# A change to a kernel

A Trainium2 kernel in raw Bass. Each change is traced through the code before it is run; then its result is given, and at the end why.

## The inputs

The reference program's inputs, by name, type and shape:

~~~text
x: float32 [4, 512, 512]
ctx_2048: float32 [4, 512, 512]
L0_ffn_attn_norm_w: float32 [512]
L0_ffn_q_w: float32 [2048, 512]
L0_ffn_k_w: float32 [512, 512]
L0_ffn_v_w: float32 [512, 512]
L0_ffn_o_w: float32 [512, 2048]
L0_ffn_q_norm_w: float32 [128]
L0_ffn_k_norm_w: float32 [128]
L0_ffn_ffn_norm_w: float32 [512]
L0_ffn_gate_w: float32 [8, 512]
L0_ffn_wg: float32 [8, 352, 512]
L0_ffn_wu: float32 [8, 352, 512]
L0_ffn_wd: float32 [8, 512, 352]
~~~

## The kernel

This version passes the check below. Parts that the changes do not touch are left out, as marked.

~~~python
import concourse.bass as bass
from concourse import mybir
from contextlib import ExitStack
F32 = mybir.dt.float32
F32R = mybir.dt.float32r
BF16 = mybir.dt.bfloat16
U32 = mybir.dt.uint32
I32 = mybir.dt.int32
ALU = mybir.AluOpType
ACT = mybir.ActivationFunctionType
AX = mybir.AxisListType
B, S, D = 4, 512, 512
P = 128
NT = B * S // P
TT = S // P
KC = D // P
HD = 128
HQ, HKV = 16, 4
G = HQ // HKV
# ... lines 20 to 24 left out
RSQRT_MAGIC = float(0x5F3759DF)
# ... lines 26 to 39 left out
    def chain(self, ins):
        self.done(ins)
        self.wait()
# ... lines 43 to 138 left out
RING_E = 2
# ... lines 140 to 143 left out
RING_W = 3
# ... lines 145 to 174 left out
def mixer(nc, x, ctxT, w_attn, wqkvo, wexp, wx_dram, qn, kn, cos, sin, w_ffn, gate_d, ident_d, mask_d, dispf_d, ident, logits, wcolf, extra, last_acc,
          x2_saved, hid_added, f_in, shifted, exped, weighed, extra_saved, row_dram, out):
    with ExitStack() as ctx:
        def sb(name, shape, dt=F32):
            return ctx.enter_context(nc.sbuf_tensor(name, shape, dt))
        def sem(name):
            return ctx.enter_context(nc.semaphore(name))
        NCH, QKV = 10, 6
        R = G * HD + HD
# ... lines 184 to 192 left out
        r2, hms = sb("r2", [P, NT]), sb("hms", [P, NT])
        acc = [last_acc] + [sb(f"acc{i}", [P, TT, D]) for i in range(1, RING_X)]
        w = [sb(f"w_{n}", [P, NCH, CH], F32R) for n in ("hi", "lo")]
# ... lines 196 to 198 left out
        hT = [sb(f"hT_{n}", [P, KC, S], F32R) for n in ("hi", "lo")]
        rot = [sb(f"rot{i}", [P, R]) for i in range(2)]
        r = sb("r", [P, TT, R])
        qT = [sb(f"qT_{n}", [P, G, S], F32R) for n in ("hi", "lo")]
        kT = [[sb(f"kT{i}_{n}", [P, S], F32R) for n in ("hi", "lo")] for i in range(2)]
# ... lines 204 to 206 left out
        aT = [sb(f"aT_{n}", [P, RING_A, S], F32R) for n in ("hi", "lo")]
        ssum, rn = sb("ssum", [P, TT, G + 1]), sb("rn", [P, TT, G + 1])
        n1, n2, n15 = (sb(n, [P, TT * (G + 1)]) for n in ("n1", "n2", "n15"))
        nscale = [sb(f"nscale{i}", [P, TT, G]) for i in range(2)]
        bias, total, rtotal = sb("bias", [P, G * TT]), sb("total", [P, G * TT]), sb("rtotal", [P, G * TT])
        NB = KC * TT
        cb = sb("cb", [P, KC, S])
        camax, camaxall, cinv, cscale = (sb(n, [P, NB]) for n in ("camax", "camaxall", "cinv", "cscale"))
# ... lines 215 to 231 left out
        bank = [ctx.enter_context(nc.psum_tensor(f"bank{i}", [P, S], F32)) for i in range(8)]
        AUX, SC, PT, PV = 2, 3, 5, 7
        TR = (PT, PT + 1, AUX, PT, AUX)
        FIRST_T, FIRST_P = (PT, PT + 1, AUX, PV), (0, 1, SC, SC + 1)
        const_in, table_in, table_step = sem("const_in"), sem("table_in"), sem("table_step")
        stage_in = [sem(f"stage_in{i}") for i in range(RING_W)]
        wq_in, wkv_in, wo_in = ([sem(f"{n}{i}") for i in range(2)] for n in ("wq_in", "wkv_in", "wo_in"))
        q_saved, kv_saved, o_saved = ([sem(f"{n}{i}") for i in range(2)] for n in ("q_saved", "kv_saved", "o_saved"))
        ehi_saved, elo_saved = [sem(f"ehi_saved{i}") for i in range(RING_E)], [sem(f"elo_saved{i}") for i in range(RING_W)]
# ... lines 241 to 244 left out
        q_rotated, kv_rotated, rope_added, k_ready = sem("q_rotated"), sem("kv_rotated"), sem("rope_added"), sem("k_ready")
        qk_tr, qk_hi, qk_lo = sem("qk_tr"), sem("qk_hi"), sem("qk_lo")
        scored, biased, exp_done, inverted = sem("scored"), sem("biased"), sem("exp_done"), sem("inverted")
        prob_ready, prob3_ready, norm_seed, norm_done, pool_own = (sem(n) for n in ("prob_ready", "prob3_ready", "norm_seed", "norm_done", "pool_own"))
# ... lines 249 to 252 left out
        camax_done, callmax_done, cinv_ready, cv_ready, cr_ready, cd_ready = (sem(n) for n in (
            "camax_done", "callmax_done", "cinv_ready", "cv_ready", "cr_ready", "cd_ready"))
        norm1_ready, xhat_ready, ainv_ready, xv_ready, xr_ready, xd_ready = (sem(n) for n in (
            "norm1_ready", "xhat_ready", "ainv_ready", "xv_ready", "xr_ready", "xd_ready"))
        xt_done, xT_ready, xp_done, x1_ready, norm2_ready, r2_ready = (sem(n) for n in (
# ... lines 258 to 287 left out
        def _(sp):
# ... lines 289 to 296 left out
            def load_ctx(f):
                if f:
                    sp.wait_ge(xp_done, TT * f)
                for k in range(KC):
                    sp.dma_start(cb[:, k, :], ctxT[f, k * P:(k + 1) * P, :]).then_inc(c_in[k], 16)
            def load_raw(n):
                kind, j, c = RAW[n]
                if n >= RING_W:
                    old, oj, oc = RAW[n - RING_W]
                    if old == "q":
                        sp.wait_ge(wqkv_lo, QKV * oj + oc + 1)
                    else:
                        sp.wait_ge(wo_lo, G * oj + oc + 1)
                sp.dma_start(stage[n % RING_W], wqkvo[j, c if kind == "q" else QKV + c, :, :]).then_inc(stage_in[n % RING_W], 16)
            def load_exp(m):
                n = NRAW + m
                if m < RING_W:
                    sp.wait_ge(wo_lo, NIT - RING_W + m + 1)
                else:
                    sp.wait_ge(elo_saved[n % RING_W], 16 * ((m - RING_W) // RING_W + 1))
                e, (at, cols, _) = m // len(PIECES), PIECES[m % len(PIECES)]
                sp.dma_start(stage[n % RING_W][:, 0:cols], wexp[e, :, at:at + cols]).then_inc(stage_in[n % RING_W], 16)
            def save_exp(m):
# ... lines 320 to 323 left out
                sp.dma_start(wx_dram[e, 1, :, at:at + cols], stage[(NRAW + m) % RING_W][:, 0:cols]).then_inc(elo_saved[(NRAW + m) % RING_W], 16)
            def save_split(g, lo, hi, saved):
                for i in range(2):
                    sp.dma_start(ws_dram[g, i, :, lo * CH:hi * CH], (wqkv(g, i) if hi <= QKV else w[i])[:, lo:hi, :].rearrange("p c n -> p (c n)").bitcast(F32)).then_inc(saved[i], 16)
            def load_split(g, lo, hi, saved, landed):
                for i in range(2):
                    sp.wait_ge(saved[i], 16 * HKV if lo >= QKV else 16 * (HKV - 1))
                    if g == 0 and hi <= QKV:
                        sp.wait_ge(first_saved[i], 32)
                    sp.dma_start(w[i][:, lo:hi, :].rearrange("p c n -> p (c n)").bitcast(F32), ws_dram[g, i, :, lo * CH:hi * CH]).then_inc(landed[i], 16)
# ... lines 334 to 336 left out
            def load_kv(j):
                sp.wait_ge(projkv, TT * j)
                load_split(j % HKV, KC, QKV, kv_saved, wkv_in)
            def load_o(j):
                sp.wait_ge(o_done, TT * j)
                load_split(j % HKV, QKV, NCH, o_saved, wo_in)
            def save_qkv(j):
                sp.wait_ge(wqkv_lo, QKV * (j + 1))
                save_split(j, 0, KC, q_saved if j else first_saved)
                save_split(j, KC, QKV, kv_saved if j else first_saved)
            def save_o(j):
                sp.wait_ge(wo_lo, G * (j + 1))
                save_split(j, QKV, NCH, o_saved)
# ... lines 350 to 356 left out
            load_x(0)
            load_ctx(0)
            for n in range(RING_W):
                load_raw(n)
            for dst, src in ((mask_sb[:, :], mask_d), (wcolf[:, :], w_ffn), (gate[:, :, :], gate_d)):
# ... lines 362 to 369 stand in the diff
            save_qkv(0)
            for it in range(NIT):
                b, g = divmod(it, HKV)
                if it + 1 < HKV:
                    save_qkv(it + 1)
                if g == 0 and 1 <= b and b + 1 < B:
                    load_x(b + 1)
                if it == 0:
                    for n in range(12, 18):
                        load_raw(n)
                if it == 1:
                    for n in range(18, 25):
                        load_raw(n)
                    save_o(0)
                    for n in range(25, 28):
                        load_raw(n)
                if 2 <= it <= HKV:
                    for n in range(28 + G * (it - 2), 28 + G * (it - 1)):
                        load_raw(n)
                if g == HKV - 1 and b:
                    save_x2(b - 1)
                for h in range(G):
                    for place in range(1, 4):
                        for kind, m in units(it, h, place):
                            if kind == "ew":
                                save_exp(m)
                                if m + RING_W < NPIECE:
# ... lines 397 to 409 left out
                if it == NIT - 2:
                    sp.wait_ge(xp_done, NT)
                    sp.dma_start(cb[:, 3, 0:NF * E], dispf_d[:, E * NT:E * NT + NF * E]).then_inc(f_in, 16)
# ... lines 413 to 422 left out
            for i in range(RING_W):
                sp.wait_ge(elo_saved[i], 16 * ((NPIECE - (i - NRAW) % RING_W + RING_W - 1) // RING_W))
        @block.gpsimd
        def _(pool):
# ... lines 427 to 433 left out
            def add_rope(j, t):
                if j == 0:
                    pool.wait_ge(kv_rotated, t + 1)
                    nc.gpsimd.tensor_tensor(r[:, t, G * HD:R], r[:, t, G * HD:R], rot[t % 2][:, G * HD:R], ALU.add).then_inc(rope_added, 1)
                    return
                pool.wait_ge(kv_rotated, TT * j + t + 1)
                nc.gpsimd.tensor_tensor(r[:, t, :], r[:, t, :], rot[t % 2][:, :], ALU.add).then_inc(rope_added, 1)
            def add_first(t):
                pool.wait_ge(q_rotated, t + 1)
                nc.gpsimd.tensor_tensor(r[:, t, 0:G * HD], r[:, t, 0:G * HD], rot[t % 2][:, 0:G * HD], ALU.add).then_inc(first_added, 1)
            def newton(j):
                own = Steps(pool, pool_own, 1 + NEWTON_STEPS * (j - 1))
                y, half = rn[:, :, :].rearrange("p t h -> p (t h)"), ssum[:, :, :].rearrange("p t h -> p (t h)")
                pool.wait_ge(norm_seed, j + 1)
                for i in range(3):
                    own.chain(nc.gpsimd.tensor_tensor(n1[:, :], y, y, ALU.mult))
                    own.chain(nc.gpsimd.tensor_tensor(n2[:, :], n1[:, :], half, ALU.mult))
                    own.chain(nc.gpsimd.tensor_tensor(n1[:, :], n15[:, :], n2[:, :], ALU.subtract))
                    if i < 2:
                        own.chain(nc.gpsimd.tensor_tensor(y, y, n1[:, :], ALU.mult))
                nc.gpsimd.tensor_tensor(y, y, n1[:, :], ALU.mult).then_inc(norm_done, 1)
                assert own.n == NEWTON_STEPS
            def normalise(it, h, q):
                pool.wait_ge(inverted, 16 * it + 4 * h + q + 1)
                p = prob[(G * it + h) % (LAG + 1)][:, P_AT[q]:P_AT[q] + KEYS[q]]
                nc.gpsimd.tensor_tensor(p, p, rtotal[:, 4 * h + q:4 * h + q + 1].broadcast_to([P, KEYS[q]]), ALU.mult).then_inc(prob_ready, 1)
            def tables():
                pool.wait_ge(table_in, 16 * 3)
                pool.wait_ge(const_in, 16 * 6)
                pool.wait_ge(cr_ready, KC)
# ... lines 464 to 466 left out
                for n in "qk":
                    nc.gpsimd.tensor_tensor(wneg[n], zero, hrow[n][:, H:HD], ALU.subtract).then_inc(table_step, 1)
                pool.wait_ge(table_step, 3)
                c3, s3 = cos_sb.rearrange("p (t h) -> p t h", h=H), sin_sb.rearrange("p (t h) -> p t h", h=H)
                for n in "qk":
                    for a in range(2):
                        sl = slice(a * H, (a + 1) * H)
                        other = hrow[n][:, 0:H] if a else wneg[n]
# ... lines 475 to 485 stand in the diff
                if g == 1 and b:
                    add_hidden(b - 1)
                for h in range(G):
                    normalise(it, h, 0)
                    normalise(it, h, 1)
# ... lines 491 to 499 left out
        def _(pe):
            def transposes_x(f, t, after=None):
                n = TT * f + t
                pe.wait_ge(xd_ready, n + 1)
                if f and t in (0, 3):
                    pe.wait_ge(qk_lo, (G + 1) * (HKV * (f - 1) + (2 if t == 0 else 3)))
                if f and t:
                    pe.wait_ge(x1_ready, n)
                for k in range(KC):
                    last = nc.tensor.transpose(tr_bank(f, t)[:, k * P:(k + 1) * P], (xw[t % 2] if f else first_rows[t])[:, k * P:(k + 1) * P], ident[:, :])
                last.then_inc(xt_done, 1)
            def product_x(f, t):
                n = TT * f + t
                pe.wait_ge(xT_ready, n + 1)
                pe.wait_ge(cd_ready, KC * (f + 1))
                for k in range(KC):
                    last = nc.tensor.matmul(bank[AUX][:, :], xT[:, k, :], cb[:, k, :], start=(k == 0), stop=(k == KC - 1))
                last.then_inc(xp_done, 1)
            def first_maxima():
                pe.wait_ge(camax_done, KC)
# ... lines 520 to 534 stand in the diff
                pe.wait_ge(x1_ready, TT * (f + 1))
                if f and t:
                    pe.wait_ge(hlo_ready, n)
                for k in range(KC):
                    last = nc.tensor.transpose(tr_bank(f, t)[:, k * P:(k + 1) * P], acc[f % RING_X][:, t, k * P:(k + 1) * P], ident[:, :])
                last.then_inc(ht_done, 1)
            def transposes_r(rb, t):
# ... lines 542 to 546 left out
                for k in range(KC):
                    last = nc.tensor.transpose(bank[AUX][:, k * P:(k + 1) * P], acc[rb % RING_X][:, t, k * P:(k + 1) * P], ident[:, :])
                last.then_inc(rt_done, 1)
            def last_transposes(t):
# ... lines 551 to 554 left out
                for k in range(KC):
                    last = nc.tensor.transpose(bank[AUX + t][:, k * P:(k + 1) * P], acc[(B - 1) % RING_X][:, t, k * P:(k + 1) * P], ident[:, :])
                last.then_inc(rt_done, 1)
            def last_route(t):
# ... lines 559 to 561 left out
                for k in range(KC):
                    last = nc.tensor.matmul(bank[PV][:, t * E:(t + 1) * E], r[:, t, k * P:(k + 1) * P], gate[:, k, :], start=(k == 0), stop=(k == KC - 1))
                last.then_inc(rl_done, 1)
            def route(rb, t):
                pe.wait_ge(tok_ready, TT * rb + t + 1)
                pe.wait_ge(gate_ready, 1)
                for k in range(KC):
                    last = nc.tensor.matmul(bank[AUX][:, 0:E], xT[:, k, :], gate[:, k, :], start=(k == 0), stop=(k == KC - 1))
                last.then_inc(rl_done, 1)
            def project(j, t, kv):
                b = j // HKV
                if j == 0:
                    pe.wait_ge(hlo_ready, t + 1)
                elif t == 0 and not kv:
                    pe.wait_ge(hlo_ready, TT * (b + 1))
                if t == 0 and j < HKV:
                    pe.wait_ge(wqkv_lo, QKV * j + (QKV if kv else KC))
                elif t == 0:
                    for i in range(2):
                        pe.wait_ge(wkv_in[i] if kv else wq_in[i], 16 * (j - HKV + 1))
# ... lines 582 to 588 stand in the diff
                    for n, (a, c) in enumerate(SPLITS):
                        last = nc.tensor.matmul(o, hT[a][:, k, t * P:(t + 1) * P], wkv(j, c, k) if kv else wq(j, c, k),
                                                start=(k == 0 and n == 0), stop=(k == KC - 1 and n == 2))
                last.then_inc(projkv if kv else projq, 1)
            def transpose_qk(j, i):
                it = j - 1
                if i == 1 and j == 0:
                    pe.wait_ge(first_added, TT)
                if i == 0:
                    pe.wait_ge(k_ready, j + 1)
                    need(pe, pt_copied, 16 * it + 4 * (G - LAG))
                if i == 2 and j:
                    b, g = divmod(it, HKV)
                    if g == 1 and b + 1 < B:
                        pe.wait_ge(x1_ready, TT * (b + 1) + 3)
                    if g == 2 and b + 1 < B:
                        pe.wait_ge(hlo_ready, TT * (b + 2))
                    if g == HKV - 1 and b:
                        pe.wait_ge(lg_ready, TT * b)
                if i >= 2:
                    need(pe, qk_lo, (G + 1) * j + {2: 0, 3: 1, 4: 3}[i])
                at = G * HD if i == 0 else (i - 1) * HD
                for t in range(TT):
                    last = nc.tensor.transpose(bank[TR[i]][:, t * P:(t + 1) * P], r[:, t, at:at + HD], ident[:, :])
                last.then_inc(qk_tr, 1)
# ... lines 614 to 630 left out
            def values(s, j):
# ... lines 632 to 637 left out
                nc.tensor.matmul(bank[PV][:, j * P:S], v[it % (LAG + 1)][:, j, :], pT[:, PT_AT[j]:PT_AT[j] + QS[j]],
                                 start=(j == 0), stop=(j == TT - 1)).then_inc(pv_step, 1)
            def output(o, t):
# ... lines 641 to 650 left out
                need(pe, o_added, TT * o + t - 1)
                for h in range(G):
                    for n, (a, c) in enumerate(SPLITS):
                        last = nc.tensor.matmul(bank[t % 2][:, :], aT[a][:, (G * o + h) % RING_A, t * P:(t + 1) * P], wo(c, h),
                                                start=(h == 0 and n == 0), stop=(h == G - 1 and n == 2))
# ... lines 656 to 671 stand in the diff
                work = {"q": lambda t: project(it + 1, t, False), "kv": lambda t: project(it + 1, t, True), "o": lambda t: output(it - 1, t),
                        "t": lambda i: transpose_qk(it + 1, i), "u": lambda i: transpose_qk(it, i),
                        "xt": lambda t: transposes_x(b + 1, t), "xp": lambda t: product_x(b + 1, t), "ht": lambda t: transposes_h(b + 1, t),
                        "rt": lambda t: transposes_r(b - 1, t), "rl": lambda t: route(b - 1, t)}
                def fill(h, place):
# ... lines 677 to 720 left out
        def _(act):
# ... lines 722 to 736 left out
            def dequantise_rows(f, t):
                act.wait_ge(xr_ready, TT * f + t + 1)
                row, back = (xw[t % 2], ascale[t % 2]) if f else (first_rows[t], ascale_all[:, t, :])
                for k in range(KC):
                    sl = slice(k * P, (k + 1) * P)
                    last = nc.scalar.activation(row[:, sl], row[:, sl], ACT.Copy, scale=back[:, k:k + 1])
                last.then_inc(xd_ready, 1)
            def copy_xT(f, t):
                n = TT * f + t
                act.wait_ge(xt_done, n + 1)
                if f:
                    act.wait_ge(xp_done, n)
                need(act, rl_done, TT * (f - 2))
                nc.scalar.activation(xT[:, :, :].rearrange("p k n -> p (k n)") if f else r[:, t, 0:D], tr_bank(f, t)[:, :], ACT.Copy).then_inc(xT_ready, 1)
            def scale_ctx(f, k):
                act.wait_ge(cinv_ready, f + 1)
                for n in range(TT):
                    sl = slice(n * P, (n + 1) * P)
                    last = nc.scalar.activation(cb[:, k, sl], cb[:, k, sl], ACT.Copy, scale=cinv[:, k * TT + n:k * TT + n + 1])
                last.then_inc(cv_ready, 1)
            def dequantise_ctx(f, k):
                act.wait_ge(cr_ready, KC * f + k + 1)
                for n in range(TT):
                    sl = slice(n * P, (n + 1) * P)
                    last = nc.scalar.activation(cb[:, k, sl], cb[:, k, sl], ACT.Copy, scale=cscale[:, k * TT + n:k * TT + n + 1])
                last.then_inc(cd_ready, 1)
# ... lines 763 to 770 left out
            def hi_qkv(j, c):
                n = RAW.index(("q", j, c))
                act.wait_ge(stage_in[n % RING_W], 16 * (n // RING_W + 1))
                if j >= 2:
                    act.wait_ge(projq if c < KC else projkv, TT * j)
                    act.wait_ge(q_saved[0] if c < KC else kv_saved[0], 16 * (j - 1))
                for sl, scale_w in pieces(c):
                    last = nc.scalar.activation(wqkv(j, 0)[:, c, sl], stage[n % RING_W][:, sl], ACT.Copy, scale=scale_w)
                last.then_inc(wqkv_hi, 1)
            def hi_o(j, c):
                n = RAW.index(("o", j, c))
                act.wait_ge(stage_in[n % RING_W], 16 * (n // RING_W + 1))
                need(act, o_done, TT * j)
                need(act, o_saved[0], 16 * j)
                nc.scalar.activation(w[0][:, QKV + c, :], stage[n % RING_W], ACT.Copy).then_inc(wo_hi, 1)
            def hi_exp(m):
                n, (_, cols, k) = NRAW + m, PIECES[m % len(PIECES)]
                act.wait_ge(stage_in[n % RING_W], 16 * (n // RING_W + 1))
# ... lines 789 to 804 left out
            def last_copy(t):
                act.wait_ge(rt_done, NT - TT + t + 1)
                act.wait_ge(qk_tr, (G + 1) * NIT)
                nc.scalar.activation(r[:, t, 0:D], bank[AUX + t][:, :], ACT.Copy).then_inc(tok_ready, 1)
            def copy_tok(rb, t):
# ... lines 810 to 812 left out
                nc.scalar.activation(xT[:, :, :], bank[AUX][:, :].rearrange("p (k n) -> p k n", n=P), ACT.Copy).then_inc(tok_ready, 1)
            def square_q(j, t):
                act.wait_ge(projq, TT * j + t + 1)
                if j:
                    act.wait_ge(rope_added, TT * j + t - 1)
# ... lines 818 to 823 left out
            def square_kv(j, t):
                b = j // HKV
                act.wait_ge(projkv, TT * j + t + 1)
                if t == 0:
                    act.wait_ge(r2_ready, b + 1)
                if j == 0:
                    need(act, rope_added, t - 1)
                nc.scalar.activation(v[j % (LAG + 1)][:, t, :], kv_bank(j, t)[:, HD:2 * HD], ACT.Copy, scale=r2[:, b * TT + t:b * TT + t + 1])
                nc.scalar.activation(rot[t % 2][:, G * HD:R], kv_bank(j, t)[:, 0:HD], ACT.Square, accum_out=ssum[:, t, G:G + 1]).then_inc(kv_squared, 1)
# ... lines 833 to 837 left out
            def copy_p(s, j):
                act.wait_ge(pt_tr, 4 * s + j + 1)
                need(act, pv_step, 4 * s + j - 3)
                nc.scalar.activation(pT[:, PT_AT[j]:PT_AT[j] + QS[j]], bank[PT + j % 2][:, 0:QS[j]], ACT.Copy).then_inc(pt_copied, 1)
            def hi_attn(s):
# ... lines 843 to 847 left out
                nc.scalar.activation(aT[0][:, s % RING_A, :], bank[PV][:, :], ACT.Copy).then_inc(at_hi, 1)
            def hi_qk(j, i):
                act.wait_ge(qk_tr, (G + 1) * j + i + 1)
                o = kT[j % 2][0][:, :] if i == 0 else qT[0][:, i - 1, :]
                nc.scalar.activation(o, bank[TR[i]][:, :], ACT.Copy).then_inc(qk_hi, 1)
            for dst, src in ((ident[:, :], ident_d), (wcol[:, :], w_attn), (cos_sb, cos), (sin_sb, sin),
                             (hrow["q"], qn.rearrange("(a d) -> a d", a=1).broadcast_to([P, HD])),
                             (hrow["k"], kn.rearrange("(a d) -> a d", a=1).broadcast_to([P, HD]))):
                act.dma_start(dst, src).then_inc(const_in, 16)
            for t in range(TT):
# ... lines 858 to 893 stand in the diff
                work = {"q": lambda t: square_q(it + 1, t), "kv": lambda t: square_kv(it + 1, t),
                        "t": lambda i: hi_qk(it + 1, i), "u": lambda i: hi_qk(it, i),
                        "xh": lambda t: normalised(b + 1, t), "xv": lambda t: scale_rows(b + 1, t), "xd": lambda t: dequantise_rows(b + 1, t),
                        "xt": lambda t: copy_xT(b + 1, t), "cv": lambda k: scale_ctx(b + 1, k), "cd": lambda k: dequantise_ctx(b + 1, k),
                        "yh": lambda t: hidden(b + 1, t), "ht": lambda t: hi_h(b + 1, t),
                        "rs": lambda t: square_rows(b - 1, t), "rt": lambda t: copy_tok(b - 1, t),
                        "wq": lambda c: hi_qkv(it + 2, c), "wo": lambda c: hi_o(it - 1, c), "ew": hi_exp}
# ... lines 901 to 937 left out
        def _(dve):
# ... lines 939 to 967 left out
            def first_ctx_maxima(k):
                dve.wait_ge(c_in[k], 16)
                nc.vector.tensor_reduce(camax[:, k * TT:(k + 1) * TT], cb[:, k, :].rearrange("p (n d) -> p n d", d=P), AX.X, ALU.max,
                                        apply_absolute_value=True).then_inc(camax_done, 1)
            def first_spread():
                dve.wait_ge(cm_turned, 1)
                nc.vector.tensor_reduce(cmx[:, :], bank[PV][0:NB, 0:P], AX.X, ALU.max).then_inc(cm_row, 1)
                dve.wait_ge(cm_row, 1)
                nc.vector.tensor_copy(cmb[:, :], cmx[:, :].broadcast_to([NB, P])).then_inc(cm_spread, 1)
            def round_fp8(z):
                own.chain(nc.vector.tensor_scalar(xm[:, :].bitcast(U32), z.bitcast(U32), EXPONENT_BITS, None, ALU.bitwise_and))
                own.chain(nc.vector.tensor_scalar(xm[:, :], xm[:, :], FP8_LEAST_NORMAL, None, ALU.max))
                own.chain(nc.vector.scalar_tensor_tensor(z, xm[:, :], FP8_ROUND, z, ALU.mult, ALU.add))
                return nc.vector.scalar_tensor_tensor(z, xm[:, :], FP8_ROUND, z, ALU.mult, ALU.subtract)
            def round_rows(f, t):
                n = TT * f + t
                dve.wait_ge(xv_ready, n + 1)
# ... lines 985 to 990 stand in the diff
                    dve.wait_ge(c_in[k], 16 * (f + 1))
                nc.vector.tensor_reduce(camax[:, :], cb[:, :, :].rearrange("p c (n k) -> p (c n) k", k=P), AX.X, ALU.max,
                                        apply_absolute_value=True).then_inc(camax_done, KC)
            def ctx_scales(f):
                if f:
                    dve.wait_ge(callmax_done, f)
                    dve.wait_ge(cd_ready, KC * f)
                else:
                    dve.wait_ge(cm_back, 1)
                own.chain(nc.vector.tensor_scalar(camax[:, :], camaxall[:, :] if f else bank[PV][:, P:P + NB], 1e-6, None, ALU.max))
                own.chain(nc.vector.reciprocal(cinv[:, :], camax[:, :]))
                own.chain(nc.vector.tensor_scalar(cscale[:, :], camax[:, :], -1.0 / FP8_MAX, None, ALU.mult))
                nc.vector.tensor_scalar(cinv[:, :], cinv[:, :], FP8_MAX, None, ALU.mult).then_inc(cinv_ready, 1)
            def round_ctx(f, k):
# ... lines 1005 to 1011 stand in the diff
                a = acc[f % RING_X][:, t, :]
                dve.wait_ge(xp_done, n + 1)
                nc.vector.tensor_tensor(a, (bank[AUX] if f else bank[FIRST_P[t]])[:, :], a, ALU.add).then_inc(x1_ready, 1)
                dve.wait_ge(x1_ready, n + 1)
                own.done(nc.vector.bn_stats(stats2[:, t, :], a))
# ... lines 1017 to 1028 left out
            def hidden_norm(f):
                rows = slice(f * TT, (f + 1) * TT)
                own.done(nc.vector.tensor_scalar(hms[:, rows], ms[:, :], 0.5e-6, None, ALU.mult))
                rsqrt(nc, own.chain, r2[:, rows], ms[:, :], t1[:, :], t2[:, :])
                dve.sem_inc(r2_ready, 1)
# ... lines 1034 to 1038 left out
            def lo_qkv(j, c):
                n = RAW.index(("q", j, c))
                dve.wait_ge(wqkv_hi, QKV * j + c + 1)
                if j >= 2:
                    dve.wait_ge(q_saved[1] if c < KC else kv_saved[1], 16 * (j - 1))
                for sl, scale_w in pieces(c):
                    last = nc.vector.scalar_tensor_tensor(wqkv(j, 1)[:, c, sl], stage[n % RING_W][:, sl], scale_w, wqkv(j, 0)[:, c, sl].bitcast(F32),
                                                          ALU.mult, ALU.subtract)
                last.then_inc(wqkv_lo, 1)
# ... lines 1048 to 1053 left out
            def lo_exp(m):
                n, (_, cols, k) = NRAW + m, PIECES[m % len(PIECES)]
                dve.wait_ge(exp_hi, m + 1)
                o, i, hi = raw[n % RING_W][:, 0:cols], stage[n % RING_W][:, 0:cols], ehi[m % RING_E][:, 0:cols].bitcast(F32)
                if k is None:
                    nc.vector.tensor_tensor(o, i, hi, ALU.subtract).then_inc(exp_lo, 1)
                else:
                    nc.vector.scalar_tensor_tensor(o, i, wcolf[:, k:k + 1], hi, ALU.mult, ALU.subtract).then_inc(exp_lo, 1)
            def route_norm(rb):
# ... lines 1063 to 1066 left out
                dve.sem_inc(rms_ready, 1)
            def keep_logits(rb, t):
                n = TT * rb + t
                dve.wait_ge(rl_done, n + 1)
                nc.vector.tensor_scalar(logits[:, n, :], bank[AUX][:, 0:E], extra[:, n, 0:1], None, ALU.mult).then_inc(lg_ready, 1)
            def rotate(j, t, kv):
                n, at, heads, name = (kv_bank(j, t)[:, 0:HD], G * HD, 1, "k") if kv else (q_bank(j, t)[:, :], 0, G, "q")
                src = n.rearrange("p (h d) -> p h d", h=heads)
                if kv:
                    dve.wait_ge(kv_squared, TT * j + t + 1)
                    if j == 0:
                        need(dve, rope_added, t - 1)
                else:
                    dve.wait_ge(q_squared, TT * j + t + 1)
                    if j:
                        dve.wait_ge(rope_added, TT * j + t - 1)
# ... lines 1083 to 1086 left out
                o = r[:, t, at:at + heads * HD].rearrange("p (h d) -> p h d", h=heads)
                o2 = rot[t % 2][:, at:at + heads * HD].rearrange("p (h d) -> p h d", h=heads)
                c, s = tab[name, "c"][:, t, :], tab[name, "s"][:, t, :]
                nc.vector.tensor_tensor(o, src, c.unsqueeze(1).broadcast_to([P, heads, HD]), ALU.mult)
                nc.vector.tensor_tensor(o2[:, :, 0:H], src[:, :, H:HD], s[:, 0:H].unsqueeze(1).broadcast_to([P, heads, H]), ALU.mult)
                last = nc.vector.tensor_tensor(o2[:, :, H:HD], src[:, :, 0:H], s[:, H:HD].unsqueeze(1).broadcast_to([P, heads, H]), ALU.mult)
                last.then_inc(kv_rotated if kv else q_rotated, 1)
            def rest_kv(j, t):
                rotate(j, t, True)
            def start_norms(j):
                b = j // HKV
                flat, u = ssum[:, :, :].rearrange("p t h -> p (t h)"), n1[:, :]
                own.chain(nc.vector.scalar_tensor_tensor(ssum[:, :, :], ssum[:, :, :], 0.5 / HD,
                                                         hms[:, b * TT:(b + 1) * TT].unsqueeze(2).broadcast_to([P, TT, G + 1]), ALU.mult, ALU.add))
# ... lines 1101 to 1113 stand in the diff
                dve.wait_ge(rope_added, TT * (j + 1))
                k = r[:, :, G * HD:R]
                nc.vector.tensor_tensor(k, k, rn[:, :, G:G + 1].broadcast_to([P, TT, HD]), ALU.mult).then_inc(k_ready, 1)
                own.chain(nc.vector.tensor_scalar(nscale[j % 2][:, :, :], rn[:, :, 0:G], -HD ** -0.5, None, ALU.mult))
            def maxima(it, h, q):
                n = 4 * h + q
                dve.wait_ge(scored, 16 * it + n + 1)
                nc.vector.tensor_scalar(prob[(G * it + h) % (LAG + 1)][:, P_AT[q]:P_AT[q] + KEYS[q]], bank[SC + q % 2][:, 0:KEYS[q]], nscale[it % 2][:, q, h:h + 1], None,
# ... lines 1122 to 1130 left out
            def lo_attn(s):
# ... lines 1132 to 1134 left out
                nc.vector.tensor_tensor(aT[1][:, s % RING_A, :], bank[PV][:, :], aT[0][:, s % RING_A, :].bitcast(F32), ALU.subtract).then_inc(at_lo, 1)
            def lo_qk(j, i):
                dve.wait_ge(qk_hi, (G + 1) * j + i + 1)
                hi, lo = (kT[j % 2][0][:, :], kT[j % 2][1][:, :]) if i == 0 else (qT[0][:, i - 1, :], qT[1][:, i - 1, :])
                nc.vector.tensor_tensor(lo, bank[TR[i]][:, :], hi.bitcast(F32), ALU.subtract).then_inc(qk_lo, 1)
            def add_output(o, t):
                dve.wait_ge(o_done, TT * o + t + 1)
                a = acc[o // HKV % RING_X][:, t, :]
                nc.vector.tensor_tensor(a, bank[t % 2][:, :], a, ALU.add).then_inc(o_added, 1)
# ... lines 1144 to 1147 left out
            for t in range(TT):
                first_row_maxima(t)
                if t + 1 < TT:
                    first_ctx_maxima(t + 1)
            own.wait()
# ... lines 1153 to 1186 stand in the diff
            for it in range(NIT):
                b, g = divmod(it, HKV)
                work = {"q": lambda t: rotate(it + 1, t, False), "kv": lambda t: rest_kv(it + 1, t), "o": lambda t: add_output(it - 1, t),
                        "t": lambda i: lo_qk(it + 1, i), "u": lambda i: lo_qk(it, i),
                        "n": lambda _: start_norms(it + 1), "m": lambda _: apply_norms(it + 1),
                        "xb": lambda t: rows_stats(b + 1, t), "xn": lambda _: rows_norm(b + 1), "xa": lambda t: row_scales(b + 1, t),
                        "xr": lambda t: round_rows(b + 1, t), "cm": lambda _: ctx_maxima(b + 1), "cs": lambda _: ctx_scales(b + 1),
                        "cr": lambda k: round_ctx(b + 1, k), "xp": lambda t: add_product(b + 1, t), "yn": lambda _: sum_norm(b + 1),
                        "yr": lambda _: hidden_norm(b + 1), "ht": lambda t: lo_h(b + 1, t),
                        "rn": lambda _: route_norm(b - 1), "rl": lambda t: keep_logits(b - 1, t),
                        "wq": lambda c: lo_qkv(it + 2, c), "wo": lambda c: lo_o(it - 1, c), "ew": lo_exp}
# ... lines 1198 to 1216 left out
            def part_shift():
                dve.wait_ge(xp_done, NT)
# ... lines 1219 to 1251 left out
            nc.vector.tensor_tensor(logits[:, NT - TT:NT, :], bank[PV][:, 0:TT * E].rearrange("p (t e) -> p t e", e=E),
                                    rms[:, NT - TT:NT].unsqueeze(2).broadcast_to([P, TT, E]), ALU.mult).then_inc(lg_ready, TT)
# ... lines 1254 to 1262 left out
def moe(nc, dispf_d, disph_d, load_expert, we, gu_in, dn_in, ident, logits, idg, ids, first, second, eoff, eneed, ecum, extra, xg, x_in, last_acc,
        x2_saved, hid_added, f_in, shifted, exped, weighed, extra_saved, row_dram, out):
    with ExitStack() as ctx:
        def sb(name, shape, dt=F32):
            return ctx.enter_context(nc.sbuf_tensor(name, shape, dt))
        def sem(name):
            return ctx.enter_context(nc.semaphore(name))
        half, ws = [sb(f"half{i}", [P, 1]) for i in range(2)], [sb(f"ws{i}", [P, 1]) for i in range(2)]
        xT = [[sb(f"xT{i}_{n}", [P, KC, P], F32R) for i in range(2)] for n in ("hi", "lo")]
        sg = [sb(f"sg{i}", [P, I]) for i in range(2)]
        h = [sb(f"hh{i}", [P, IP]) for i in range(2)]
        hT = [[sb(f"hT2_{i}_{n}", [P, IC, P], F32R) for i in range(2)] for n in ("hi", "lo")]
# ... lines 1275 to 1281 left out
        xtr_done, xT_ready, up_done, silu_done, h_ready = (sem(n) for n in ("xtr_done", "xT_ready", "eup_done", "esilu_done", "h_ready"))
# ... lines 1283 to 1285 left out
        JT = 2 * NT
# ... lines 1287 to 1295 left out
        sl, hi = sb("sl", [P, JT]), sb("hi", [P, JT])
# ... lines 1297 to 1318 left out
        def _(sp):
            def landed(e, down):
                sp.wait_ge((dn_in if down else gu_in)[e % RING_WE], 32 * (e // RING_WE + 1))
                sp.sem_inc(dn_ready if down else gu_ready, 1)
# ... lines 1323 to 1330 left out
            sp.sem_inc(up_done, 1)
            sp.sem_inc(down_done, 1)
# ... lines 1333 to 1351 left out
        def _(pool):
# ... lines 1353 to 1368 left out
            def other_rows(i):
# ... lines 1370 to 1374 left out
                pool.sem_inc(out_free, 1)
# ... lines 1376 to 1385 left out
        def _(pe):
            def transposes(i):
                pe.wait_ge(x_in[i % NG], 16 * (i // NG + 1))
                if i:
                    pe.wait_ge(xT_ready, i)
# ... lines 1391 to 1393 left out
            def up(i, at):
                pe.wait_ge(xT_ready, i + 1)
# ... lines 1396 to 1449 left out
        def _(act):
# ... lines 1451 to 1469 left out
            nc.scalar.activation(iotas[:, :, :], iotab.unsqueeze(2).broadcast_to([P, P, JT]), ACT.Copy).then_inc(spread, 1)
# ... lines 1471 to 1486 left out
        def _(dve):
# ... lines 1488 to 1498 left out
            def lo_x(i):
# ... lines 1500 to 1502 left out
                nc.vector.tensor_tensor(xT[1][i % 2][:, :, :], xtr[:, :].rearrange("p (k n) -> p k n", n=P), xT[0][i % 2][:, :, :].bitcast(F32),
                                        ALU.subtract).then_inc(xT_ready, 1)
            def slot_weight(i):
                if i >= 2:
                    dve.wait_ge(ws_ready, i - 1)
                nc.vector.tensor_scalar(half[i % 2][:, :], xg[i % NG][:, W2:W2 + 1], second[:, i:i + 1], None, ALU.mult).then_inc(half_ready, 1)
# ... lines 1509 to 1511 left out
                nc.vector.scalar_tensor_tensor(ws[i % 2][:, :], xg[i % NG][:, W1:W1 + 1], first[:, i:i + 1], half[i % 2][:, :], ALU.mult, ALU.add).then_inc(ws_ready, 1)
# ... lines 1513 to 1559 left out
            for c in range(2):
                some = slice(c * NT, (c + 1) * NT)
                V.tensor_tensor(oh[:, :, some], iotas[:, :, some], lob[:, some].unsqueeze(1).broadcast_to([P, P, NT]), ALU.is_equal).then_inc(onehots, 1)
# ... lines 1563 to 1602 left out
def kernel(x, ctx_2048, L0_ffn_attn_norm_w, L0_ffn_q_w, L0_ffn_k_w, L0_ffn_v_w, L0_ffn_o_w, L0_ffn_q_norm_w, L0_ffn_k_norm_w,
# ... lines 1604 to 1614 left out
    kv = np.concatenate([kT, vT], axis=2).reshape(HKV, 2, 2, P, 2 * HD)
# ... lines 1616 to 1651 left out
~~~

## The check

Each version is built for the chip and then run in the instruction-level simulator with its race detector on. The run must end, and the outputs must be finite and agree with the reference within bounds. A version can fail by a data race, a semaphore race, a deadlock, NaN or inf, wrong values, a read of memory that it has not written, or a refusal by the build. The simulator fills memory that was never written with NaN and refuses most reads of bytes that still belong to an earlier tile.

## Change 1, to the kernel above

~~~diff
--- before.py
+++ after.py
@@ -362,8 +362,10 @@
                 sp.dma_start(dst, src).then_inc(table_in, 16)
             for n in range(RING_W, QKV):
                 load_raw(n)
+            for n in range(QKV, QKV + RING_W):
+                load_raw(n)
             save_x1(0)
-            for n in range(QKV, 2 * QKV):
+            for n in range(QKV + RING_W, 2 * QKV):
                 load_raw(n)
             load_x(1)
             load_ctx(1)
@@ -475,11 +477,15 @@
                         nc.gpsimd.tensor_tensor(tab[n, "c"][:, :, sl], c3, hrow[n][:, sl].unsqueeze(1).broadcast_to([P, TT, H]), ALU.mult).then_inc(table_step, 1)
                         nc.gpsimd.tensor_tensor(tab[n, "s"][:, :, sl], s3, other.unsqueeze(1).broadcast_to([P, TT, H]), ALU.mult).then_inc(table_step, 1)
             nc.gpsimd.memset(n15[:, :], 1.5).then_inc(pool_own, 1)
+            pool.wait_ge(cinv_ready, 1)
+            for k in range(KC):
+                blocks = cb[:, k, :].rearrange("p (n d) -> p n d", d=P)
+                nc.gpsimd.tensor_tensor(blocks, blocks, cinv[:, k * TT:(k + 1) * TT].unsqueeze(2).broadcast_to([P, TT, P]), ALU.mult).then_inc(cv_ready, 1)
             tables()
             for t in range(TT):
+                add_rope(0, t)
+            for t in range(TT):
                 add_first(t)
-            for t in range(TT):
-                add_rope(0, t)
             for it in range(NIT):
                 b, g = divmod(it, HKV)
                 work = {"kv": lambda t: add_rope(it + 1, t), "n": lambda _: newton(it + 1), "cm": lambda _: column_maxima(b + 1)}
@@ -520,15 +526,13 @@
                 nc.tensor.transpose(bank[PV][0:NB, 0:P], camax[:, :], ident[:, :]).then_inc(cm_turned, 1)
                 pe.wait_ge(cm_spread, 1)
                 nc.tensor.transpose(bank[PV][:, P:P + NB], cmb[:, :], ident[0:NB, 0:NB]).then_inc(cm_back, 1)
-            def first_products():
-                for k in range(KC):
-                    pe.wait_ge(cd_ready, k + 1)
-                    for t in range(TT):
-                        if k == 0:
-                            pe.wait_ge(xT_ready, t + 1)
-                        last = nc.tensor.matmul(bank[FIRST_P[t]][:, :], r[:, t, k * P:(k + 1) * P], cb[:, k, :], start=(k == 0), stop=(k == KC - 1))
-                        if k == KC - 1:
-                            last.then_inc(xp_done, 1)
+            def first_product(k, t):
+                pe.wait_ge(cd_ready, k + 1)
+                if k == 0:
+                    pe.wait_ge(xT_ready, t + 1)
+                last = nc.tensor.matmul(bank[FIRST_P[t]][:, :], r[:, t, k * P:(k + 1) * P], cb[:, k, :], start=(k == 0), stop=(k == KC - 1))
+                if k == KC - 1:
+                    last.then_inc(xp_done, 1)
             def transposes_h(f, t):
                 n = TT * f + t
                 pe.wait_ge(acc_ready, n + 1)
@@ -582,7 +586,7 @@
                 need(pe, kv_rotated if kv else q_rotated, TT * j + t if j else t - 1)
                 if t == 0:
                     need(pe, o_added, TT * (j - 2))
-                if j == 0 and not kv:
+                if j == 0 and kv:
                     pe.wait_ge(x1_ready, TT)
                 o = kv_bank(j, t)[:, 0:2 * HD] if kv else q_bank(j, t)[:, :]
                 for k in range(KC):
@@ -656,16 +660,26 @@
                 last.then_inc(o_done, 1)
             pe.wait_ge(const_in, 16 * 6)
             first_maxima()
-            for t in range(TT):
-                transposes_x(0, t)
-            first_products()
+            transposes_x(0, 0)
+            transposes_x(0, 1)
+            first_product(0, 0)
+            first_product(0, 1)
+            transposes_x(0, 2)
+            first_product(0, 2)
+            transposes_x(0, 3)
+            first_product(0, 3)
+            for k in range(1, KC):
+                for t in range(TT):
+                    first_product(k, t)
             for t in range(TT):
                 transposes_h(0, t)
             for t in range(TT):
+                project(0, t, True)
+            for t in range(TT - 1):
                 project(0, t, False)
-            for t in range(TT):
-                project(0, t, True)
-            for i in range(G):
+            transpose_qk(0, 0)
+            project(0, TT - 1, False)
+            for i in range(1, G):
                 transpose_qk(0, i)
             for it in range(NIT):
                 b, g = divmod(it, HKV)
@@ -858,36 +872,38 @@
                 normalised(0, t)
             for t in range(TT):
                 scale_rows(0, t)
-            for t in range(TT):
-                scale_ctx(0, t)
-                dequantise_rows(0, t)
-                if t:
-                    copy_xT(0, t - 1)
-            copy_xT(0, TT - 1)
+            dequantise_rows(0, 0)
+            dequantise_rows(0, 1)
+            copy_xT(0, 0)
+            dequantise_ctx(0, 0)
+            copy_xT(0, 1)
+            dequantise_rows(0, 2)
+            copy_xT(0, 2)
+            dequantise_rows(0, 3)
             act.wait_ge(const_in, 16 * 6)
             nc.scalar.activation(identb[:, :], ident[:, :], ACT.Copy)
-            dequantise_ctx(0, 0)
+            copy_xT(0, 3)
+            dequantise_ctx(0, 1)
             hi_qkv(0, 0)
-            dequantise_ctx(0, 1)
+            dequantise_ctx(0, 2)
             hi_qkv(0, 1)
-            dequantise_ctx(0, 2)
             hi_qkv(0, 2)
             dequantise_ctx(0, 3)
-            hi_qkv(0, 3)
+            for c in range(3, QKV):
+                hi_qkv(0, c)
             for t in range(TT):
                 hidden(0, t)
             for t in range(TT):
                 hi_h(0, t)
-            hi_qkv(0, 4)
-            hi_qkv(0, 5)
+            for t in range(TT):
+                square_kv(0, t)
             for t in range(TT):
                 square_q(0, t)
                 hi_qkv(1, t)
-            for t in range(TT):
-                square_kv(0, t)
+            hi_qk(0, 0)
             hi_qkv(1, 4)
             hi_qkv(1, 5)
-            for i in range(G):
+            for i in range(1, G):
                 hi_qk(0, i)
             for it in range(NIT):
                 b, g = divmod(it, HKV)
@@ -985,6 +1001,8 @@
                 need(dve, xr_ready, n)
                 if f:
                     dve.wait_ge(cr_ready, KC * (f + 1))
+                elif t == 2:
+                    dve.wait_ge(cr_ready, 1)
                 round_fp8(xw[t % 2][:, :] if f else first_rows[t]).then_inc(xr_ready, 1)
             def ctx_maxima(f):
                 for k in range(KC):
@@ -1005,7 +1023,7 @@
                 n = KC * f + k
                 dve.wait_ge(cv_ready, n + 1)
                 need(dve, cr_ready, n)
-                dve.wait_ge(xr_ready, TT * f if f else TT)
+                dve.wait_ge(xr_ready, TT * f if f else (TT if k else 2))
                 round_fp8(cb[:, k, :]).then_inc(cr_ready, 1)
             def add_product(f, t):
                 n = TT * f + t
@@ -1101,13 +1119,24 @@
                 own.chain(nc.vector.tensor_scalar(u.bitcast(U32), flat.bitcast(U32), 1, None, ALU.logical_shift_right))
                 nc.vector.tensor_scalar(rn[:, :, :].rearrange("p t h -> p (t h)").bitcast(I32), u.bitcast(I32), -1.0,
                                         RSQRT_MAGIC - 2.0 ** 22, ALU.mult, ALU.add).then_inc(norm_seed, 1)
-            def first_norms():
-                y, half = rn[:, :, :].rearrange("p t h -> p (t h)"), ssum[:, :, :].rearrange("p t h -> p (t h)")
-                dve.wait_ge(norm_seed, 1)
+            def first_norms(lo, hi):
+                shape = [P, TT, hi - lo]
+                half, y = ssum[:, :, lo:hi], rn[:, :, lo:hi]
+                m1, m2 = (n[:, 0:TT * (hi - lo)].rearrange("p (t h) -> p t h", t=TT) for n in (n1, n2))
+                own.chain(nc.vector.scalar_tensor_tensor(half, half, 0.5 / HD, hms[:, 0:TT].unsqueeze(2).broadcast_to(shape), ALU.mult, ALU.add))
+                own.chain(nc.vector.tensor_scalar(m1.bitcast(U32), half.bitcast(U32), 1, None, ALU.logical_shift_right))
+                own.chain(nc.vector.tensor_scalar(y.bitcast(I32), m1.bitcast(I32), -1.0, RSQRT_MAGIC - 2.0 ** 22, ALU.mult, ALU.add))
                 for i in range(3):
-                    own.chain(nc.vector.tensor_tensor(n1[:, :], y, y, ALU.mult))
-                    own.chain(nc.vector.scalar_tensor_tensor(n2[:, :], n1[:, :], -1.0, half, ALU.mult, ALU.mult))
-                    own.chain(nc.vector.scalar_tensor_tensor(y, n2[:, :], 1.5, y, ALU.add, ALU.mult))
+                    own.chain(nc.vector.tensor_tensor(m1, y, y, ALU.mult))
+                    own.chain(nc.vector.scalar_tensor_tensor(m2, m1, -1.0, half, ALU.mult, ALU.mult))
+                    own.chain(nc.vector.scalar_tensor_tensor(y, m2, 1.5, y, ALU.add, ALU.mult))
+            def first_keys():
+                dve.wait_ge(rope_added, TT)
+                k = r[:, :, G * HD:R]
+                nc.vector.tensor_tensor(k, k, rn[:, :, G:G + 1].broadcast_to([P, TT, HD]), ALU.mult).then_inc(k_ready, 1)
+            def first_scale():
+                own.chain(nc.vector.tensor_scalar(nscale[0][:, :, :], rn[:, :, 0:G], -HD ** -0.5, None, ALU.mult))
+                dve.sem_inc(norm_seed, 1)
                 dve.sem_inc(norm_done, 1)
             def apply_norms(j):
                 dve.wait_ge(norm_done, j + 1)
@@ -1153,34 +1182,36 @@
             first_scales()
             first_spread()
             ctx_scales(0)
-            for t in range(TT):
-                round_rows(0, t)
-            for k in range(KC):
+            round_rows(0, 0)
+            round_rows(0, 1)
+            round_ctx(0, 0)
+            round_rows(0, 2)
+            round_rows(0, 3)
+            for k in range(1, KC):
                 round_ctx(0, k)
             dve.wait_ge(const_in, 16 * 6)
-            for c in range(RING_W):
+            for c in range(QKV):
                 lo_qkv(0, c)
             for t in range(TT):
                 add_product(0, t)
             sum_norm(0)
-            lo_qkv(0, 3)
+            hidden_norm(0)
             for t in range(TT):
                 lo_h(0, t)
-            hidden_norm(0)
-            lo_qkv(0, 4)
-            lo_qkv(0, 5)
             dve.wait_ge(table_in, 16 * 3)
             nc.vector.tensor_tensor(gate[:, :, :], gate[:, :, :], wcolf[:, :].unsqueeze(2).broadcast_to([P, KC, E]), ALU.mult).then_inc(gate_ready, 1)
             dve.wait_ge(table_step, 11)
             for t in range(TT):
+                rest_kv(0, t)
+            first_norms(G, G + 1)
+            first_keys()
+            for t in range(TT):
                 rotate(0, t, False)
                 lo_qkv(1, t)
-            for t in range(TT):
-                rest_kv(0, t)
-            start_norms(0)
-            first_norms()
-            apply_norms(0)
-            for i in range(G):
+            first_norms(0, G)
+            first_scale()
+            lo_qk(0, 0)
+            for i in range(1, G):
                 lo_qk(0, i)
             lo_qkv(1, 4)
             lo_qkv(1, 5)
~~~

### Trace

1. The diff, hunk by hunk.
 - SP: `load_raw(6..8)` moves ahead of `save_x1(0)`; `stage` slots 0 to 2, `wqkv_lo`.
 - Pool: new multiplies of `cb[:, k, :]` by `cinv`, incrementing `cv_ready`; `add_rope(0, t)` moves ahead of `add_first(t)`.
 - PE: `first_product(k, t)` is interleaved with `transposes_x`; banks 0, 1, 3, 4 against 5, 6, 2, 7.
 - PE: the `x1_ready` wait moves from q to kv; kv projects first; `transpose_qk(0, 0)` precedes `project(0, 3, False)`.
 - ACT: `scale_ctx(0, *)` is gone; rows, copies and `hi_qkv` are reordered; `square_kv` precedes `square_q`.
 - DVE: new rounding order and waits; `first_norms(lo, hi)`, `first_keys`, `first_scale` replace start, norms and apply; `hidden_norm(0)` goes before `lo_h`.

2. SP. `load_raw(6)` reuses the slot of n=3 and waits `wqkv_lo >= 4`; n=7 waits 5 and n=8 waits 6. Can `save_x1(0)` be held for ever behind them? DVE runs `lo_qkv(0, 0..5)` before `add_product`. ACT issues `hi_qkv(0, 3..5)` before `hidden`, and `load_raw(3..5)` waits `wqkv_lo` 1 to 3. Every wait looks backwards, so no cycle. Slot reuse is safe because lo follows hi on each piece.

3. Pool scaling. Who orders the ctx load and `cinv` before the multiply? DVE reads `cb` after `wait_ge(c_in[k], 16)`, chains `cinv` through `own`, and puts `cinv_ready` on the final `cinv` write. The slice `cinv[:, k*TT:(k+1)*TT]` is the four scales that `scale_ctx` used. Both inputs are SBUF, shapes [128,4,128]; the operands are legal on Pool. Each Q7 core serves its own partitions, and no Pool multiply reads another's output.

4. `cv_ready` now has two sources: Pool for 1 to 4, ACT from 5. Could a wait for 1..4 be met by ACT? ACT's `scale_ctx(1, k)` waits `cinv_ready >= 2`, which DVE gives after `round_ctx(0, 3)` has passed `cv_ready >= 4`. That orders them. ACT formerly saw `cinv_ready` before reading `cscale`; now `dequantise_ctx(0, k)` waits `cr_ready`, and DVE chained `cscale` before that. Rewriting `cinv` for f=1 waits `cd_ready >= 4`, which follows Pool's reads.

5. Rounding uses shared `xm`. The completion sequence is rows 0, 1 (`xr_ready` 2), ctx 0 (waits `xr_ready >= 2`), row 2 (waits `xr_ready >= 2`, `cr_ready >= 1`), row 3, ctx 1 (waits `xr_ready >= 4`, `cr_ready >= 1`), then ctx 2, 3. Each use waits for the previous final instruction.

6. Opening on ACT and PE. Rows 0, 1 give `xd_ready` 2; PE transposes into banks 5, 6. ACT copies x0, dequantises ctx 0, copies x1. PE `first_product(0, 0)` needs `cd_ready` 1, `xT_ready` 1; `(0, 1)` needs `xT_ready` 2. Then transpose 2 needs `xd_ready` 3, which ACT issues without needing `xt_done` 3. ACT `copy_xT(0, 2)` meets `xt_done` 3; product 2, transpose 3, `copy_xT(0, 3)` follow likewise. Bank 7 carries `cm_back` values, but transpose 3 depends on rows rounded after `ctx_scales(0)` read them. Product groups own separate banks, start at k=0 and stop at k=3; PE keeps matmul order as the Trainium skill states for TensorE. No stall.

7. ACT then does `hi_qkv(0, 0)` after `copy_xT(0, 3)`, so all row transposes have completed. The definition of `wqkv(0, ...)` is left out, so an alias of its pieces 3..5 is not decidable.

8. kv first on PE. `kv_bank` and `q_bank` are left out. The earlier kv projection followed `hlo_ready >= 4`; now t=0 needs only `hlo_ready >= 1`. If kv used a bank from 5, 6, 2, 7, `lo_h` could still be reading it. The `need(..., t - 1)` at j=0 implies two banks; the moved `x1_ready, TT` wait fits banks of `FIRST_P`, which are not the h-transpose banks. The q projection comes later on PE, so it inherits that wait. This remains an unseen definition, not a fault.

9. q, k order. PE `project(0, 2, True)` needs `kv_rotated` 1: DVE `rest_kv(0, 0)` needs `kv_squared` 1; ACT needs `r2_ready` 1, from `hidden_norm(0)`, now earlier. `square_kv(0, 3)` needs `rope_added` 2, and Pool now does `add_rope` first. `first_keys` waits `rope_added >= 4`; PE's `transpose_qk(0, 0)` waits `k_ready` 1. DVE gives it before any q rotation, so `project(0, 3, False)` is reachable: it needs `q_rotated` 2. ACT `hi_qkv(1, 3)` needs load 9, hence `wqkv_lo` 7, given by `lo_qkv(1, 0)` after `rotate(0, 0)`. Loads 10, 11 need 8 and 9. No cycle.

10. Swapped Pool order: `rope_added >= 3` used to imply `add_first` complete before `square_q(1, 0)` reuses `rot[0]`. Does that lose an order? ACT reaches it only after `hi_qk(0, 1..3)`, which need `qk_tr >= 2`; PE's `transpose_qk(0, 1)` waits `first_added, TT`. DVE reaches it after `lo_qk(0, 1)`. Closed.

11. Early key transpose: it reads `r[:, t, 512:640]`; DVE rotates q into 0:512. It writes bank 5, whose h reader finished by `hlo_ready` 4. The i=3 transpose into bank 5 needs `qk_lo` 1, supplied by `lo_qk(0, 0)`.

12. `first_norms(4, 5)`: `ssum[:, :, 4:5]` is complete by `kv_squared` 4; ACT's later q squares write columns 0..3. `n1[:, 0:4]` becomes [128,4,1], and the second call uses 16 of 20 columns. All dependent operations are chained. The arithmetic equals the former seed plus three steps. `first_norms(0, 4)` follows `q_squared` 4. `first_scale` supplies `nscale[0]`, `norm_seed` 1 and `norm_done` 1, so `newton(1)` still waits 2.

13. `hidden_norm(0)` now directly follows `sum_norm(0)` and reads `ms` with no wait of its own. Formerly `lo_h` stood between. VectorE program order does not make read-after-write safe, per the Trainium skill's VectorE page. Whether `sum_norm` ends with a chained write of `ms` is in left-out lines; undecidable. `hms` itself is complete before `first_norms`, since the chained `rsqrt` waits past its `own.done`.

14. Weighing: no cycle, lost value or unordered pair follows from printed lines. Residual risks are the `ms` read, kv banks and the `wqkv(0)` alias, all unseen. The riskiest new access is Pool's in-place `cb` write, closed by `pool.wait_ge(cinv_ready, 1)` and `dve.wait_ge(cv_ready, n + 1)`. The forecast is a pass, with a data race as the likeliest alternative.

Verdict before the run: it passes the check (chance of passing: 75 in 100).

### Result

The version passed the check. It also gave the right result on a Trainium2 chip.

## Why change 1 passed

A near version deadlocked:

~~~text
DeadlockException: Deadlock detected!
simulate(): machine quiescent with 33 timeline(s) still parked — deadlock:
  core 0 I-1033: parked on SemWait { wait: SyncWait { sync_type: semaphore, id: 176, ant_name: Some("cr_ready"), wait_mode: sem_ge_imm, wait_value: Some(4), wait_reg: None }, receive_overhead_ns: 35 }
  core 0 I-11841: parked on SemWait { wait: SyncWait { sync_type: semaphore, id: 182, ant_name: Some("xr_ready"), wait_mode: sem_ge_imm, wait_value: Some(4), wait_reg: None }, receive_overhead_ns: 7 }
[cut]
~~~

From that version to this one:

~~~diff
--- before.py
+++ after.py
@@ -1002,4 +1002,6 @@
                 if f:
                     dve.wait_ge(cr_ready, KC * (f + 1))
+                elif t == 2:
+                    dve.wait_ge(cr_ready, 1)
                 round_fp8(xw[t % 2][:, :] if f else first_rows[t]).then_inc(xr_ready, 1)
             def ctx_maxima(f):
@@ -1022,5 +1024,5 @@
                 dve.wait_ge(cv_ready, n + 1)
                 need(dve, cr_ready, n)
-                dve.wait_ge(xr_ready, TT * f if f else TT)
+                dve.wait_ge(xr_ready, TT * f if f else (TT if k else 2))
                 round_fp8(cb[:, k, :]).then_inc(cr_ready, 1)
             def add_product(f, t):
~~~

The most delicate place is the opening order on the Vector queue: `round_rows(0, 0)`, `round_rows(0, 1)`, `round_ctx(0, 0)`, `round_rows(0, 2)`, `round_rows(0, 3)`. When `round_ctx(0, 0)` is reached, only two increments of `xr_ready` have been issued. The wait `dve.wait_ge(xr_ready, TT * f if f else (TT if k else 2))` asks for exactly 2, so it can be met.

The near version kept `TT`, that is 4, for that first block. The other two increments stand behind the wait on the same in-order queue. The message shows I-11841 parked on `xr_ready` with value 4, likely this wait. I-1033, parked on `cr_ready` with value 4, is likely Pool's `pool.wait_ge(cr_ready, KC)` in `tables()`, starved because `round_ctx(0, 0)` never ran. The deciding rule comes from the code: a queue cannot pass a wait whose missing increments it issues later itself.

The other differing line, `elif t == 2:` with `dve.wait_ge(cr_ready, 1)`, guards the shared `xm`. `round_fp8` returns its last operation unchained, and that operation reads `xm`. Without the wait, `round_rows(0, 2)` could overwrite `xm` while the final operation of `round_ctx(0, 0)` still reads it. That variant was not run.

The trace in hindsight. The forecast was right. Step 5 decided it: it ran the order "rows 0, 1 (`xr_ready` 2), ctx 0 (waits `xr_ready >= 2`)" and saw `cr_ready >= 1` ahead of row 2, which covers both lines that differ from the near version. Step 14 names the Pool write of `cb` as riskiest, while the near run points at the rounding order.

Steps 7, 8 and 13 rested on left-out lines: the `wqkv(0, ...)` alias, the kv banks and the end of `sum_norm`. The passing check found no fault at any of the three in the simulator. The right result on a chip agrees but does not prove that every order there is guaranteed.

To carry over. When calls on one engine are interleaved differently, recount every fixed wait value against the increments that the same queue has issued before it. Then check that a scratch buffer shared by the interleaved calls still has a completion wait at each new switch.
